# A change to a kernel

A Trainium2 kernel in raw Bass. Each change is traced through the code before it is run; then its result is given, and at the end why.

## The inputs

From the reference program:

~~~python
kernel_name = 'mk_decoder_postln_d1_seqx_r4_4a61b1'
~~~

The reference program's inputs, by name, type and shape:

~~~text
x: float32 [8, 112, 1024]
ctx_4096: float32 [8, 375, 1024]
L0_attn_Wq: float32 [1024, 1024]
L0_attn_Wk: float32 [1024, 1024]
L0_attn_Wv: float32 [1024, 1024]
L0_attn_Wo: float32 [1024, 1024]
L0_ffn_weight: float32 [1024, 1024]
L0_ffn_bias: float32 [1024]
L0_ffn_lora_A: float32 [3, 16, 1024]
L0_ffn_lora_B: float32 [3, 1024, 16]
L0_ffn_lora_start_indices: int32 [4]
~~~

## The kernel

This version passes the check below. Parts that the changes do not touch are left out, as marked.

~~~python
from contextlib import ExitStack
import numpy as np
import concourse.bass as bass
from concourse import mybir
F32 = mybir.dt.float32
F32R = mybir.dt.float32r
I32 = mybir.dt.int32
ALU = mybir.AluOpType
ACT = mybir.ActivationFunctionType
AX = mybir.AxisListType
P = 128
B = 8
S = 112
D = 1024
KT = D // P
HD = 64
PAIRS = D // (2 * HD)
HB = B // 2
HT = HB * S
LK = 375
LKP = LK + 1
CR = 125
CC = LK // CR
R = 16
NA = 3
RA = NA * R
BIAS_ROW = RA
SECOND = 64
EPS = 1e-5
MASKED = -2e9
# ... lines 31 to 36 stand in the diff
NB = 8
A0, X0, W0, S0, F0 = 0, 57344, 114688, 155648, 192000
BASE = 16512
GROUPS = ([(0, 0), (1, 0), (2, 0), (0, 1), (1, 1), (2, 1), (3, 0), (4, 0), (5, 0), (6, 0),
           (3, 1), (4, 1), (5, 1), (6, 1)]
          + [(0, 0), (1, 0), (2, 0), (0, 1), (1, 1), (2, 1)]
          + [(i, n) for i in range(3, TILES) for n in range(2)])
WO = 2 * TILES
FIRST_HALF = 0
TURNS = ["a0", "a1", "a2", "b0", "b1", "a3", "b2", "a4", "a5", "b3", "a6", "b4", "b5", "b6", "b7"]
AT_TURN = {name: q for q, name in enumerate(TURNS)}
LOW = ["A0", "A1"]
def any_yet(n):
# ... lines 50 to 55 stand in the diff
    return slice(i * P, i * P + P)
def segments(i):
    t, out = i * P, []
    while t < i * P + P:
        b, s = divmod(t, S)
# ... lines 61 to 64 left out
def build(nc, x_feat, x_tok, qkv_w, wo_w, ffn_w, ctx_feat, ctx_tok, starts, rotary, causal,
          identity, route, out):
    st = ExitStack()
    with st:
        def at(name, shape, where, dt=F32):
            return nc.alloc_sbuf_tensor_at(name, shape, dt, offset=BASE + where)
        def sem(name):
            return st.enter_context(nc.semaphore(name))
        x1_rows = nc.dram_tensor("x1_rows", [B * S, D], F32, kind="Internal").ap()
# ... lines 74 to 83 left out
        w_mix = at("w_mix", [P, KT, P], W0 + 36864)
        qk = [[at(f"{n}{i}", [P, B, S], S0 + 7168 * i + 3584 * m)
               for m, n in enumerate(("q_feat", "k_feat"))] for i in range(2)]
        v_feat = at("v_feat", [P, B, S], S0 + 14336)
        v_tok = at("v_tok", [S, B, P], S0 + 17920)
        prob = [at(f"prob{i}", [S, HB, S], S0 + 22016 + 1792 * i) for i in range(4)]
# ... lines 90 to 108 stand in the diff
            size = 4
            for n in shape[1:]:
                size *= n
            spot[0] += -size % 32 + size
            return at(name, shape, spot[0] - (-size % 32 + size), dt)
        cprob_t = small("cprob_t", [CR, CC, S])
        ident = small("ident", [P, P])
# ... lines 116 to 121 left out
        sel = small("sel", [RA, B])
# ... lines 123 to 127 left out
        stats = small("stats", [P, 5, 2, 6])
        norm = [small("norm1", [P, TILES, 6]), small("norm2", [S, B, 6]), small("norm3", [P, TILES, 6])]
        ctop = small("ctop", [S, B, 4])
        assert spot[0] <= 212800, spot
        bank = [st.enter_context(nc.psum_tensor(f"bank{i}", [P, 512], F32)) for i in range(8)]
        PROD = bank[0:2]
        TURN = bank[2:4]
        SCORE = bank[4:6]
        HEADS = bank[6]
        GROUP = [bank[0], bank[7], bank[1]] + [bank[g % 2] for g in range(2 * WO - 3)]
        MIX = [bank[5], bank[7]]
        CSCORE = bank[4]
        CTURN = bank[6]
        const_in, warm_set = sem("const_in"), sem("warm_set")
# ... lines 142 to 154 left out
        heads_done, heads_rounded = sem("heads_done"), sem("heads_rounded")
        heads_rest = sem("heads_rest")
        routed, power_set = sem("routed"), sem("power_set")
        wo_in = [sem(f"wo_in{q}") for q in range(2 * NB)]
        wo_rounded, wo_rest = sem("wo_rounded"), sem("wo_rest")
        x_t_in = [sem(f"x_t_in{i}") for i in range(4)]
        group_done, wo_added, wo_stats = sem("group_done"), sem("wo_added"), sem("wo_stats")
        aggr = [sem(f"aggr{n}") for n in range(3)]
        var_set = [sem(f"var_set{n}") for n in range(3)]
# ... lines 164 to 191 stand in the diff
        @block.sync
        def _(sp):
# ... lines 194 to 204 left out
            for s in range(2, PAIRS):
                for w in range(2):
                    sp.wait_ge(w_mixed, 2 * (s - 2) + w + 1)
                    sp.dma_start(w_raw[w][:, :, :], qkv_w[s, w]).then_inc(w_in[w], 16)
                sp.wait_ge(w_rest, 3 * (s - 2) + 3)
# ... lines 210 to 338 stand in the diff
            i = TILES - 1
            for n in range(2):
                sp.wait_ge(last_ready[1 - n], 1)
                cols = slice(HALF * (1 - n), HALF * (1 - n) + HALF)
                sp.dma_start(out_rows[tile_of(i), cols], y_t[i % 3][:, cols]).then_inc(y_out[i % 3], 16)
# ... lines 344 to 347 left out
        def _(pe):
            def project_part(k, w, h, to):
                for a, b in ((w_hi[w], x_hi), (w_hi[w], x_lo), (w_lo[w], x_hi)):
                    last = pe.matmul(to[:, 0:HT], a[:, k, :], b[:, k, HT * h:HT * h + HT],
# ... lines 352 to 354 left out
            def project(w, h, to):
                for k in range(KT):
                    last = project_part(k, w, h, to)
# ... lines 358 to 400 left out
            def step(s, u):
# ... lines 402 to 429 left out
                project(2, 1, PROD[1])
                pe.wait_ge(prob_t_kept, 4 * p + 3)
# ... lines 432 to 438 stand in the diff
                    pe.wait_ge(w0_rest[w], 1)
                pe.wait_ge(x_rest, k + 1)
                for h in range(2):
                    last = project_part(k, w, h, (PROD, SCORE)[w][h])
                    if k == KT - 1:
                        last.then_inc(proj_done, 1)
# ... lines 445 to 493 left out
            def part(of, i, n, k, to, ends=True):
                cols = tile_of(i)
                for a, w in ((act_hi, 0), (act_hi, 1), (act_lo, 0)):
                    last = pe.matmul(to[:, :], a[:, k, cols], weight(of, n, k, w),
# ... lines 498 to 500 left out
            def wait_bank(g):
                before = 0 if g == 3 else g - 2
                if before < WO:
                    pe.wait_ge(wo_added, before + 1)
                else:
                    pe.wait_ge(y_kept, before - WO + 1)
            def wo(i, n):
                g = group_of(i, n, 0)
                wait_bank(g)
                pe.wait_ge(wo_rest, NB * (n + 1))
                for k in range(KT):
                    last = part(0, i, n, k, GROUP[g])
                last.then_inc(group_done, 1)
# ... lines 514 to 527 stand in the diff
                pe.wait_ge(x1_ready, i + 1)
                if q:
                    pe.wait_ge(turn_rest, 2 * q)
                for c in range(2):
                    for k in range(4):
                        f = (4 * c + k) * P
                        last = pe.transpose(TURN[c][:, k * P:k * P + P], x_t[i % 4][:, f:f + P],
                                            ident[:, :])
                    last.then_inc(turned, 1)
            def turn_row(b):
                q = AT_TURN[f"b{b}"]
                pe.wait_ge(x2_ready, b + 1)
                pe.wait_ge(turn_rest, 2 * q)
# ... lines 541 to 547 stand in the diff
                pe.wait_ge(turn_rest, 2 * AT_TURN[f"a{min(b, TILES - 1)}"] + 2)
                if b:
                    pe.wait_ge(cexped, b)
                for j in range(CJ):
                    pe.wait_ge(cf_rest, CJ * b + j + 1)
                    for k in range(CK * j, CK * j + CK):
                        for a, c in ((act_hi, cf_hi), (act_hi, cf_lo), (act_lo, cf_hi)):
                            last = pe.matmul(CSCORE[0:S, 0:LKP], a[:, k, tokens_of(b)], c[:, k, :],
                                             start=(k == 0 and a is act_hi and c is cf_hi),
                                             stop=(k == KT - 1 and a is act_lo))
                    last.then_inc(cscored, 1)
            def turn_cprob(b, low):
# ... lines 560 to 562 left out
                if low:
                    pe.wait_ge(t_added, low)
                for c in range(CC):
                    last = pe.transpose(CTURN[0:CR, c * S:(c + 1) * S],
                                        cprob[:, c * CR:(c + 1) * CR], ident[0:S, 0:S])
                last.then_inc(cturned, 1)
            def cross_mix(b):
# ... lines 570 to 574 left out
                for c in range(CC):
                    pe.wait_ge(ct_in[c], 32 * (b + 1))
                    for n in range(2):
                        last = pe.matmul(MIX[n][0:S, :], cprob_t[:, c, :],
                                         ct[c][:, HALF * n:HALF * n + HALF],
                                         start=(c == 0), stop=(c == CC - 1))
# ... lines 581 to 587 stand in the diff
                    pe.wait_ge(t_added, c)
                to = CTURN
                for k in range(KT):
                    if k == 0:
                        pe.matmul(to[:, 0:2 * S], a_both[:, k, :], act_hi[:, k, cols],
# ... lines 593 to 595 left out
                    if k > 0:
                        last = pe.matmul(to[:, 0:2 * S], a_both[:, k, :], act_hi[:, k, cols],
                                         start=False, stop=(k == KT - 1))
                last.then_inc(t_done, 1)
            for k in range(KT):
                if k == 0:
                    pe.wait_ge(qk_kept, 4 * PAIRS)
                    pe.wait_ge(heads_rest, 2 * PAIRS - 2)
                if k in (0, 4):
                    pe.wait_ge(wo_rest, 4 + k)
# ... lines 606 to 682 left out
        def _(act):
# ... lines 684 to 746 left out
            act.activation(w_hi[0][:, :, :], w_mix0[:, :, :], ACT.Copy).then_inc(w0_rounded[0], 1)
# ... lines 748 to 750 left out
            act.activation(w_hi[1][:, :, :], w_mix[:, :, :], ACT.Copy).then_inc(w0_rounded[1], 1)
# ... lines 752 to 754 left out
            act.activation(w_hi[2][:, :, :], w_raw[2][:, :, :], ACT.Copy).then_inc(w0_rounded[2], 1)
# ... lines 756 to 760 left out
            for s in range(1, PAIRS - 1):
                step(s)
            def round_wo(q):
                n, at_q = divmod(q, NB)
# ... lines 765 to 772 stand in the diff
            exponentials(p, 0)
            exponentials(p, 1)
# ... lines 775 to 793 left out
            for q in range(NB, NB + 4):
                round_wo(q)
            round_heads(s, 1)
            for q in range(NB + 4, 2 * NB):
# ... lines 798 to 809 stand in the diff
                act.activation(x_t[i % 4][:, :], x_t[i % 4][:, :], ACT.Identity,
# ... lines 811 to 817 stand in the diff
                cols, w = (tile_of(i), P) if name[0] == "a" else (tokens_of(i), S)
                for c in range(2):
                    act.wait_ge(turned, 2 * q + c + 1)
                    act.activation(act_hi[:, 4 * c:4 * c + 4, cols],
                                   TURN[c][:, 0:4 * w].rearrange("p (k s) -> p k s", k=4),
                                   ACT.Copy).then_inc(turn_rounded, 1)
            def cross_exp(b):
                act.wait_ge(cshifted, b + 1)
                if b:
                    act.wait_ge(cturned, b)
                act.activation(cprob[:, 0:LK], CSCORE[0:S, 0:LK], ACT.Exp,
                               bias=ctop[:, b, 1:2], accum_out=ctop[:, b, 2:3]).then_inc(cexped, 1)
            def keep_cprob_t(b):
                act.wait_ge(cturned, b + 1)
                if b:
                    act.wait_ge(ct_used, CC * b)
# ... lines 834 to 856 stand in the diff
                act.wait_ge(group_done, f + 1)
# ... lines 858 to 865 stand in the diff
                act.wait_ge(shift_set[2], i + 1)
                act.activation(y_t[i % 3][:, :], y_t[i % 3][:, :], ACT.Identity,
                               bias=norm[2][:, i, 5:6], scale=norm[2][:, i, 4:5]).then_inc(y_ready, 1)
            for m in range(4):
                round_cf(m)
# ... lines 871 to 969 stand in the diff
            norm_y(0)
            round_turned("b7")
# ... lines 972 to 980 left out
            keep_y(TILES - 1, 0)
            norm_y(TILES - 2)
            i = TILES - 1
            act.wait_ge(shift_set[2], i + 1)
            act.activation(y_t[i % 3][:, 0:HALF], y_t[i % 3][:, 0:HALF], ACT.Identity,
# ... lines 986 to 992 stand in the diff
            dve.tensor_tensor(mix[:, :, 0, :], raw[:, :, 0, :], raw[:, :, 1, :], ALU.add)
            dve.tensor_tensor(mix[:, :, 1, :], raw[:, :, 0, :], raw[:, :, 1, :],
                              ALU.subtract).then_inc(w0_mixed[0], 1)
            dve.wait_ge(w0_rounded[0], 1)
            dve.tensor_tensor(w_lo[0][:, :, :], w_mix0[:, :, :],
                              w_hi[0][:, :, :].bitcast(F32), ALU.subtract).then_inc(w0_rest[0], 1)
            for k in range(KT):
                dve.wait_ge(x_rounded, k + 1)
                dve.tensor_tensor(x_lo[:, k, :], x_raw[:, k, :], x_hi[:, k, :].bitcast(F32),
                                  ALU.subtract).then_inc(x_rest, 1)
            dve.wait_ge(w0_rounded[2], 1)
            dve.tensor_tensor(w_lo[2][:, :, :], w_raw[2][:, :, :],
                              w_hi[2][:, :, :].bitcast(F32), ALU.subtract).then_inc(w0_rest[2], 1)
# ... lines 1006 to 1102 left out
            def add_wo(g):
                i, n = GROUPS[g]
                cols, slot = slice(HALF * n, HALF * n + HALF), i % 4
                if n == 0:
                    dve.wait_ge(x_t_in[slot], 32 if i < 4 else 64)
                dve.wait_ge(group_done, g + 1)
                dve.tensor_tensor(x_t[slot][:, cols], GROUP[g][:, :], x_t[slot][:, cols],
                                  ALU.add).then_inc(wo_added, 1)
                dve.wait_ge(wo_added, g + 1)
                dve.bn_stats(stats[:, slot, n, :], x_t[slot][:, cols]).then_inc(wo_stats, 1)
                if n == 1:
                    dve.wait_ge(wo_stats, g + 1)
                    dve.bn_aggr(norm[0][:, i, 0:2], stats[:, slot, :, :]).then_inc(aggr[0], 1)
                    centre(0, i, P)
            def rest_turned(name):
                q, i = AT_TURN[name], int(name[1:])
                cols, w = (tile_of(i), P) if name[0] == "a" else (tokens_of(i), S)
                for c in range(2):
                    ks = slice(4 * c, 4 * c + 4)
                    dve.wait_ge(turn_rounded, 2 * q + c + 1)
                    dve.tensor_tensor(act_lo[:, ks, cols],
                                      TURN[c][:, 0:4 * w].rearrange("p (k s) -> p k s", k=4),
                                      act_hi[:, ks, cols].bitcast(F32),
                                      ALU.subtract).then_inc(turn_rest, 1)
            def cross_top(b):
                dve.wait_ge(cscored, CJ * b + CJ)
                dve.tensor_reduce(ctop[:, b, 0:1], CSCORE[0:S, 0:LK], AX.X,
                                  ALU.max).then_inc(ctopped, 1)
                dve.wait_ge(ctopped, b + 1)
                dve.tensor_scalar(ctop[:, b, 1:2], ctop[:, b, 0:1], -1.0, None,
                                  ALU.mult).then_inc(cshifted, 1)
# ... lines 1134 to 1164 stand in the diff
                    dve.wait_ge(group_done, f + 1)
                    src = GROUP[f][:, :]
                else:
                    dve.wait_ge(y_kept, f - WO + 1)
                    src = y_t[i % 3][:, HALF * n:HALF * n + HALF]
                dve.bn_stats(stats[:, i % 3, n, :], src).then_inc(y_stats, 1)
                if n == 1:
# ... lines 1172 to 1178 stand in the diff
            rest_turned("a1")
            cross_top(0)
            add_wo(7)
            rest_turned("a2")
# ... lines 1183 to 1188 left out
            add_wo(9)
            add_wo(10)
            rest_turned("b1")
            add_row(2)
            rest_turned("a3")
            add_wo(11)
# ... lines 1195 to 1206 stand in the diff
            add_wo(13)
            rest_turned("a5")
# ... lines 1209 to 1239 left out
        def _(pool):
# ... lines 1241 to 1251 left out
            def prepare_w(s):
                for w in range(2):
                    pool.wait_ge(w_in[w], 16 * s + 16)
                    before = 3 * (s - 2) + 2 if w == 0 else 3 * (s - 1) + 1
                    if any_yet(before):
                        pool.wait_ge(w_rest, before)
# ... lines 1258 to 1267 left out
            for s in range(1, PAIRS):
                prepare_w(s)
# ... lines 1270 to 1282 stand in the diff
                v = norm[which][0:width, i, :]
                pool.wait_ge(var_set[which], 2 * i + 2)
                pool.tensor_tensor(v[:, 4:5], v[:, 2:3], minus_half[0:width, :],
                                   ALU.pow).then_inc(rstd_set[which], 1)
                pool.wait_ge(rstd_set[which], i + 1)
# ... lines 1288 to 1371 stand in the diff
def constants():
# ... lines 1373 to 1376 left out
    causal = np.where(np.tril(np.ones((S, S), bool)), 0.0, MASKED).astype(np.float32)
# ... lines 1378 to 1420 left out
~~~

## The check

Each version is built for the chip and then run in the instruction-level simulator with its race detector on. The run must end, and the outputs must be finite and agree with the reference within bounds. A version can fail by a data race, a semaphore race, a deadlock, NaN or inf, wrong values, a read of memory that it has not written, or a refusal by the build. The simulator fills memory that was never written with NaN and refuses most reads of bytes that still belong to an earlier tile. The race detector takes semaphore waits and drains, with what follows from them, as order. Queue order serves between TensorE's matmuls and transposes, except in the row-tile case below; on another engine it does not order a compute instruction's write after an earlier compute instruction's read, whatever the distance. It also counts as data races, when nothing orders them, two engines on one PSUM bank and 32-partition quadrant, reads included; two matmuls from different row tiles of one tiling mode into one bank and quadrant; and two Pool instructions in which different Q7 cores both read or both write the same 16 partitions, the cores being counted from each operand's start partition. A wait on an engine's compute instruction covers its earlier compute instructions. Most reads of SBUF or PSUM bytes last written under another tensor's name are refused, padding included.

## Change 1, to the kernel above

~~~diff
--- before.py
+++ after.py
@@ -31,6 +31,7 @@
 WARM_UP = 6
 SCORE_SCALE = 1.0 / (2.0 * HD ** 0.5)
 TILES = B * S // P
+ROWS = 3
 HALF = D // 2
 CJ = 4
 CK = KT // CJ
@@ -50,6 +51,19 @@
     return n > 0
 def group_of(i, n, ffn):
     return next(g for g in range(WO * ffn, WO * ffn + WO) if GROUPS[g] == (i, n))
+def pieces(b):
+    t, out = b * S, []
+    while t < b * S + S:
+        i, r = divmod(t, P)
+        n = min(P - r, b * S + S - t)
+        out.append((i, r, t - b * S, n))
+        t += n
+    return out
+def rows_in(b, n=None):
+    before = sum(len(pieces(c)) for c in range(b % ROWS, b, ROWS))
+    return 16 * (before + (len(pieces(b)) if n is None else n))
+def copies_of(i):
+    return [(b, n + 1) for b in range(B) for n, piece in enumerate(pieces(b)) if piece[0] == i]
 def tokens_of(b):
     return slice(b * S, b * S + S)
 def tile_of(i):
@@ -90,19 +104,23 @@
         prob_t = [at(f"prob_t{i}", [S, HB, S], S0 + 29184 + 1792 * i) for i in range(4)]
         half_w = [[at(f"wo{n}", [P, NB, 2, HALF], where, F32R) for n, where in enumerate((W0, X0))],
                   [at(f"ffn{n}", [P, NB, 2, HALF], where, F32R) for n, where in enumerate((W0, X0))]]
-        wo_raw = ([at(f"wo_raw{q}", [P, 4, P], F0 + 2048 * q) for q in range(NB)]
-                  + [at(f"wo_raw{NB + q}", [P, 4, P], X0 + 32768 + 2048 * q) for q in range(NB)])
+        wo_raw = [at(f"wo_raw{q}", [P, HALF], F0 + 2048 * q) for q in range(NB)]
+        half_raw = [at(f"half_raw{n}", [P, NB, 2, HALF], where) for n, where in enumerate((W0, X0))]
         cf_hi = at("cf_hi", [P, KT, LKP], X0 + 32768, F32R)
         cf_lo = at("cf_lo", [P, KT, LKP], X0 + 32768 + 12032, F32R)
-        cf_raw = [at(f"cf_raw{i}", [P, CK, LKP], W0 + 32768 + 3008 * i) for i in range(2)]
+        cf_raw = at("cf_raw", [P, KT, LKP], X0 + 32768 + 12032)
         ct = [at(f"ctx_tok{c}", [CR, D], S0 + 4096 * c) for c in range(CC)]
-        row = [at(f"row{i}", [S, D], S0 + 12288 + 4096 * i) for i in range(2)]
-        ff_raw = [at(f"ff_raw{i}", [P, 4, P], S0 + 20480 + 2048 * i) for i in range(3)]
-        a_both = at("a_both", [P, KT, P], S0 + 26624, F32R)
-        cprob = at("cprob", [S, LKP], S0 + 30720)
-        b_low = at("b_low", [P, KT, P], S0 + 32224)
+        row = [at(f"row{i}", [S, D], (S0 + 12288, S0 + 16384, S0 + 30720)[i]) for i in range(ROWS)]
+        a_both = at("a_both", [P, KT, P], S0 + 20480, F32R)
+        a_raw = at("a_raw", [P, KT, P], S0 + 20480)
+        cprob = at("cprob", [S, LKP], S0 + 24576)
+        t_sum = at("t_sum", [RA, 2 * S], S0 + 26080)
+        b_hi = at("b_hi", [P, KT, P], W0 + 32768, F32R)
+        b_lo = at("b_lo", [P, KT, P], W0 + 36864, F32R)
+        b_raw = at("b_raw", [P, KT, P], W0 + 36864)
         x_t = [at(f"x_t{i}", [P, D], F0 + 4096 * i) for i in range(4)]
-        t_low = at("t_low", [P, B * S], F0 + 12288)
+        t_both = at("t_both", [P, B * S], S0 + 27008, F32R)
+        warm = at("warm", [P, HT], F0 + 12288)
         y_t = [at(f"y_t{i}", [P, D], F0 + 4096 * i) for i in range(3)]
         spot = [F0 + 16384]
         def small(name, shape, dt=F32):
@@ -164,28 +182,26 @@
         rstd_set = [sem(f"rstd_set{n}") for n in range(3)]
         shift_set = [sem(f"shift_set{n}") for n in range(3)]
         x1_ready = sem("x1_ready")
-        x1_stored = [sem(f"x1_stored{i}") for i in range(4)]
-        row_in = [sem(f"row_in{i}") for i in range(2)]
+        row_in = [sem(f"row_in{i}") for i in range(ROWS)]
         turned, turn_rounded, turn_rest = sem("turned"), sem("turn_rounded"), sem("turn_rest")
-        cf_in = [sem(f"cf_in{i}") for i in range(2)]
+        cf_in = [sem(f"cf_in{j}") for j in range(CJ)]
         cf_rounded, cf_rest = sem("cf_rounded"), sem("cf_rest")
         ct_in, ct_used = [sem(f"ct_in{c}") for c in range(CC)], sem("ct_used")
         cscored, ctopped, cshifted = sem("cscored"), sem("ctopped"), sem("cshifted")
         cexped, cinverted, cturned = sem("cexped"), sem("cinverted"), sem("cturned")
         cprob_t_kept, cadded, cstats = sem("cprob_t_kept"), sem("cadded"), sem("cstats")
         x2_ready = sem("x2_ready")
-        ff_in = [sem(f"ff_in{i}") for i in range(3)]
+        ff_in = [sem(f"ff_in{u}") for u in range(2 * NB)]
+        a_in, a_rounded, a_rest = sem("a_in"), sem("a_rounded"), sem("a_rest")
         ff_added, ff_rounded, ff_rest = sem("ff_added"), sem("ff_rounded"), sem("ff_rest")
-        b_low_in, low_set = sem("b_low_in"), sem("low_set")
-        t_done, t_part_kept, t_added, t_masked = (sem("t_done"), sem("t_part_kept"),
-                                                  sem("t_added"), sem("t_masked"))
+        b_in, b_rounded, b_rest, low_set = sem("b_in"), sem("b_rounded"), sem("b_rest"), sem("low_set")
+        t_done, t_part_kept, t_added = sem("t_done"), sem("t_part_kept"), sem("t_added")
+        t_rounded, t_rest = sem("t_rounded"), sem("t_rest")
         y_kept, y_stats, y_ready = sem("y_kept"), sem("y_stats"), sem("y_ready")
         last_ready = [sem(f"last_ready{n}") for n in range(2)]
         y_out = [sem(f"y_out{i}") for i in range(3)]
         block = st.enter_context(nc.Block())
         last_s, last_p = PAIRS - 1, PAIRS - 2
-        A_BLOCKS = (8, 9)
-        BLOCKS = [(0, q) for q in range(NB)] + [(2, h) for h in range(2)] + [(1, q) for q in range(NB)]
         def weight(of, n, k, part):
             q, kk = 4 * (k // 4), k % 4
             return half_w[of][n][:, q:q + 4, part, kk * P:kk * P + P]
@@ -210,129 +226,105 @@
                 sp.dma_start(w_raw[2][:, :, :], qkv_w[s, 2]).then_inc(w_in[2], 16)
             def load_wo(n, q):
                 kh, j = divmod(q, 4)
-                sp.dma_start(wo_raw[NB * n + q][:, :, :],
+                to = wo_raw[q][:, :] if n == 0 else half_raw[1][:, q, 1, :]
+                sp.dma_start(to.rearrange("p (k c) -> p k c", k=4),
                              wo_w[4 * n + j, :, 4 * kh:4 * kh + 4, :]).then_inc(wo_in[NB * n + q], 16)
             def load_x(i):
                 if i >= 4:
-                    sp.wait_ge(x1_stored[i - 4], 16)
                     sp.wait_ge(turned, 2 * AT_TURN[f"a{i - 4}"] + 2)
+                    for b, n in copies_of(i - 4):
+                        sp.wait_ge(row_in[b % ROWS], rows_in(b, n))
                 for b, s, r, n in segments(i):
                     sp.dma_start(x_t[i % 4][r:r + n, :],
                                  x_tok[s:s + n, b, :, :].rearrange("s k f -> s (k f)")
                                  ).then_inc(x_t_in[i % 4], 16)
             def load_cf(m):
                 b, j = divmod(m, CJ)
-                if m >= 2:
-                    sp.wait_ge(cf_rest, m - 1)
-                sp.dma_start(cf_raw[m % 2][:, :, :],
+                if b:
+                    sp.wait_ge(cscored, CJ * (b - 1) + j + 1)
+                sp.dma_start(cf_raw[:, CK * j:CK * j + CK, :],
                              ctx_feat[b, j // 2, :, CK * (j % 2):CK * (j % 2) + CK, :]
-                             ).then_inc(cf_in[m % 2], 16)
+                             ).then_inc(cf_in[j], 16)
             def load_ct(b):
                 for c in range(CC):
                     if b:
                         sp.wait_ge(ct_used, CC * (b - 1) + c + 1)
                     sp.dma_start(ct[c][0:S, :], ctx_tok[b, 0:S, c, :]).then_inc(ct_in[c], 16)
                     sp.dma_start(ct[c][S:CR, :], ctx_tok[b, S:CR, c, :]).then_inc(ct_in[c], 16)
-            def store_x1(i):
+            def copy_row(b, which):
+                if b >= ROWS:
+                    sp.wait_ge(turned, 2 * AT_TURN[f"b{b - ROWS}"] + 2)
+                i, r, s, n = pieces(b)[which]
                 sp.wait_ge(x1_ready, i + 1)
-                sp.dma_start(x1_rows[tile_of(i), :], x_t[i % 4][:, :]).then_inc(x1_stored[i % 4], 16)
-            def load_row(b):
-                for i in sorted({(b * S) // P, (b * S + S - 1) // P}):
-                    sp.wait_ge(x1_stored[i % 4], 16 * (i // 4 + 1))
-                if b >= 2:
-                    sp.wait_ge(turned, 2 * AT_TURN[f"b{b - 2}"] + 2)
-                sp.dma_start(row[b % 2][:, :], x1_rows[tokens_of(b), :]).then_inc(row_in[b % 2], 16)
+                sp.dma_start(row[b % ROWS][s:s + n, :], x_t[i % 4][r:r + n, :]
+                             ).then_inc(row_in[b % ROWS], 16)
             def load_ff(u):
-                if u >= 3:
-                    sp.wait_ge(ff_rest, u - 2)
-                n, q = BLOCKS[u]
-                if n == 2:
-                    src = ffn_w[0, :, 4 * q:4 * q + 4, :]
-                else:
-                    kh, j = divmod(q, 4)
-                    src = ffn_w[1 + 4 * n + j, :, 4 * kh:4 * kh + 4, :]
-                sp.dma_start(ff_raw[u % 3][:, :, :], src).then_inc(ff_in[u % 3], 16)
+                n, q = divmod(u, NB)
+                kh, j = divmod(q, 4)
+                sp.wait_ge(group_done, group_of(TILES - 1, n, 0) + 1)
+                sp.dma_start(half_raw[n][:, q, 1, :].rearrange("p (k c) -> p k c", k=4),
+                             ffn_w[1 + 4 * n + j, :, 4 * kh:4 * kh + 4, :]).then_inc(ff_in[u], 16)
             for q in range(NB):
                 load_wo(0, q)
             sp.wait_ge(proj_done, 6 * PAIRS)
             for q in range(NB):
                 load_wo(1, q)
-            load_cf(0)
-            load_cf(1)
+            for m in range(4):
+                load_cf(m)
             for i in range(4):
                 sp.wait_ge(wo_rest, 2 * i + 2)
                 load_x(i)
             sp.wait_ge(heads_done, 2 * PAIRS)
             load_ct(0)
-            for u in range(3):
-                load_ff(u)
-            sp.dma_start(b_low[0:SECOND, :, :],
-                         ffn_w[1:KT + 1, 0:SECOND, KT, :].rearrange("j p c -> p j c")
-                         ).then_inc(b_low_in, 16)
-            for m in range(2, 6):
+            sp.dma_start(a_raw[:, :, :], ffn_w[0, :, 0:KT, :]).then_inc(a_in, 16)
+            sp.dma_start(b_raw[:, :, :], ffn_w[1:KT + 1, :, KT, :].rearrange("j p c -> p j c")
+                         ).then_inc(b_in, 16)
+            copy_row(0, 0)
+            copy_row(1, 0)
+            for m in range(4, 8):
                 load_cf(m)
-            store_x1(0)
-            load_row(0)
-            store_x1(1)
+            copy_row(1, 1)
             load_x(4)
-            store_x1(2)
-            load_row(1)
+            copy_row(2, 0)
             load_x(5)
-            load_cf(6)
-            load_cf(7)
-            load_x(6)
             for m in range(8, 12):
                 load_cf(m)
+            copy_row(2, 1)
             load_ct(1)
             for m in range(12, 16):
                 load_cf(m)
-            load_row(2)
+            copy_row(3, 0)
+            load_x(6)
             load_ct(2)
-            load_cf(16)
-            load_cf(17)
-            load_ff(3)
-            load_ff(4)
-            load_ff(5)
-            store_x1(3)
-            load_row(3)
+            for u in range(4):
+                load_ff(u)
+            copy_row(3, 1)
+            copy_row(4, 0)
+            for m in range(16, 20):
+                load_cf(m)
             load_ct(3)
-            load_ff(6)
-            load_ff(7)
-            load_ff(8)
-            load_cf(18)
-            load_cf(19)
-            load_cf(20)
-            load_cf(21)
-            store_x1(4)
-            load_row(4)
+            for u in range(4, 8):
+                load_ff(u)
+            copy_row(4, 1)
+            copy_row(5, 0)
+            for m in range(20, 24):
+                load_cf(m)
             load_ct(4)
-            load_ff(9)
-            load_ff(10)
-            store_x1(5)
-            load_cf(22)
-            load_cf(23)
-            load_cf(24)
-            load_cf(25)
-            load_row(5)
+            copy_row(5, 1)
+            copy_row(6, 0)
+            for m in range(24, 28):
+                load_cf(m)
             load_ct(5)
-            store_x1(6)
-            load_ff(11)
-            load_ff(12)
-            load_cf(26)
-            load_cf(27)
-            load_cf(28)
-            load_cf(29)
-            load_row(6)
+            for u in range(8, 12):
+                load_ff(u)
+            copy_row(6, 1)
+            copy_row(7, 0)
+            for m in range(28, 32):
+                load_cf(m)
             load_ct(6)
-            load_ff(13)
-            load_ff(14)
-            load_ff(15)
-            load_cf(30)
-            load_cf(31)
-            load_ff(16)
-            load_row(7)
+            for u in range(12, 16):
+                load_ff(u)
             load_ct(7)
-            load_ff(17)
             for i in range(TILES - 1):
                 sp.wait_ge(y_ready, i + 1)
                 sp.dma_start(out_rows[tile_of(i), :], y_t[i % 3][:, :]).then_inc(y_out[i % 3], 16)
@@ -432,7 +424,7 @@
                 turn_v(s, 0)
             pe.wait_ge(warm_set, 1)
             for _ in range(WARM_UP):
-                pe.matmul(bank[7][:, 0:HT], t_low[:, 0:P], t_low[:, 0:HT], start=True, stop=True)
+                pe.matmul(bank[7][:, 0:HT], warm[:, 0:P], warm[:, :], start=True, stop=True)
             for k, w in ([(k, 0) for k in range(4)] + [(k, 1) for k in range(4)]
                          + [(k, w) for k in range(4, KT) for w in range(2)]):
                 if k == 0:
@@ -514,14 +506,15 @@
             def ffn(i, n):
                 g = group_of(i, n, 1)
                 wait_bank(g)
-                pe.wait_ge(ff_rest, NB + (NB + 2) * n)
+                pe.wait_ge(ff_rest, NB + NB * n)
                 pe.wait_ge(turn_rest, 2 * AT_TURN[f"b{i + 1}"] + 2)
                 for k in range(KT):
                     part(1, i, n, k, GROUP[g], ends=False)
-                pe.wait_ge(b_low_in, 16)
-                pe.wait_ge(low_set, 3)
-                pe.wait_ge(t_masked, (i * P + P - 1) // (2 * S) + 1)
-                pe.matmul(GROUP[g][:, :], t_low[:, tile_of(i)], b_low[:, 4 * n:4 * n + 4, :],
+                pe.wait_ge(b_rest, 1)
+                pe.wait_ge(t_rest, 2 * ((i * P + P - 1) // (2 * S)) + 2)
+                pe.matmul(GROUP[g][:, :], t_both[:, tile_of(i)], b_hi[:, 4 * n:4 * n + 4, :],
+                          start=False, stop=False)
+                pe.matmul(GROUP[g][:, :], t_both[:, tile_of(i)], b_lo[:, 4 * n:4 * n + 4, :],
                           start=False, stop=True).then_inc(group_done, 1)
             def turn_tile(i):
                 q = AT_TURN[f"a{i}"]
@@ -541,7 +534,7 @@
                 for c in range(2):
                     for k in range(4):
                         f = (4 * c + k) * P
-                        last = pe.transpose(TURN[c][:, k * S:k * S + S], row[b % 2][:, f:f + P],
+                        last = pe.transpose(TURN[c][:, k * S:k * S + S], row[b % ROWS][:, f:f + P],
                                             ident[0:S, 0:S])
                     last.then_inc(turned, 1)
             def cross_score(b):
@@ -581,7 +574,7 @@
                     last.then_inc(ct_used, 1)
             def low_rank(c, turns):
                 cols = slice(2 * c * S, 2 * c * S + 2 * S)
-                pe.wait_ge(ff_rest, NB + 2)
+                pe.wait_ge(a_rest, 1)
                 pe.wait_ge(turn_rest, 2 * AT_TURN[f"b{2 * c + 1}"] + 2)
                 pe.wait_ge(cprob_t_kept, turns)
                 if c:
@@ -765,8 +758,8 @@
                 act.wait_ge(wo_in[q], 16)
                 act.wait_ge(proj_done, 6 * PAIRS - 2 + (0, 0, 0, 1, 1, 1, 2, 2)[at_q] if n == 0
                             else 6 * PAIRS)
-                act.activation(half_w[0][n][:, at_q, 0, :], wo_raw[q][:, :, :],
-                               ACT.Copy).then_inc(wo_rounded, 1)
+                src = wo_raw[q][:, :] if n == 0 else half_raw[1][:, at_q, 1, :]
+                act.activation(half_w[0][n][:, at_q, 0, :], src, ACT.Copy).then_inc(wo_rounded, 1)
             s, p = last_s, last_p
             round_w(s, 2)
             keep_v_tok(p, 1)
@@ -798,12 +791,8 @@
                 round_wo(q)
             def round_cf(m):
                 b, j = divmod(m, CJ)
-                act.wait_ge(cf_in[m % 2], 16 * (m // 2) + 16)
-                if b:
-                    act.wait_ge(cscored, CJ * (b - 1) + j + 1)
-                else:
-                    act.wait_ge(wo_rest, 2 * NB)
-                act.activation(cf_hi[:, CK * j:CK * j + CK, :], cf_raw[m % 2][:, :, :],
+                act.wait_ge(cf_in[j], 16 * b + 16)
+                act.activation(cf_hi[:, CK * j:CK * j + CK, :], cf_raw[:, CK * j:CK * j + CK, :],
                                ACT.Copy).then_inc(cf_rounded, 1)
             def norm_x1(i):
                 act.wait_ge(shift_set[0], i + 1)
@@ -811,7 +800,7 @@
                                bias=norm[0][:, i, 5:6], scale=norm[0][:, i, 4:5]).then_inc(x1_ready, 1)
             def norm_x2(b):
                 act.wait_ge(shift_set[1], b + 1)
-                act.activation(row[b % 2][:, :], row[b % 2][:, :], ACT.Identity,
+                act.activation(row[b % ROWS][:, :], row[b % ROWS][:, :], ACT.Identity,
                                bias=norm[1][:, b, 5:6], scale=norm[1][:, b, 4:5]).then_inc(x2_ready, 1)
             def round_turned(name):
                 q, i = AT_TURN[name], int(name[1:])
@@ -834,23 +823,24 @@
                 act.activation(cprob_t[:, :, :], CTURN[0:CR, 0:CC * S],
                                ACT.Copy).then_inc(cprob_t_kept, 1)
             def round_ff(u):
-                n, q = BLOCKS[u]
-                if n == 2:
-                    act.wait_ge(ff_in[u % 3], 16 * (u // 3) + 16)
-                    to = a_both[:, 4 * q:4 * q + 4, :]
+                n, q = divmod(u, NB)
+                if q // 4 == n:
+                    act.wait_ge(ff_added, 4 * n + q % 4 + 1)
                 else:
-                    if q // 4 == n:
-                        act.wait_ge(ff_added, 4 * n + q % 4 + 1)
-                    else:
-                        act.wait_ge(ff_in[u % 3], 16 * (u // 3) + 16)
-                    act.wait_ge(group_done, group_of(TILES - 1, n, 0) + 1)
-                    to = half_w[1][n][:, q, 0, :]
-                act.activation(to, ff_raw[u % 3][:, :, :], ACT.Copy).then_inc(ff_rounded, 1)
+                    act.wait_ge(ff_in[u], 16)
+                act.activation(half_w[1][n][:, q, 0, :], half_raw[n][:, q, 1, :],
+                               ACT.Copy).then_inc(ff_rounded, 1)
+            def round_low():
+                act.wait_ge(a_in, 16)
+                act.activation(a_both[:, :, 0:SECOND], a_raw[:, :, 0:SECOND],
+                               ACT.Copy).then_inc(a_rounded, 1)
+                act.wait_ge(b_in, 16)
+                act.activation(b_hi[:, :, :], b_raw[:, :, :], ACT.Copy).then_inc(b_rounded, 1)
             def keep_t_part(c):
-                cols = slice(2 * c * S, 2 * c * S + 2 * S)
                 act.wait_ge(t_done, c + 1)
-                act.wait_ge(low_set, 3)
-                act.activation(t_low[0:RA, cols], CTURN[SECOND:SECOND + RA, 0:2 * S],
+                if c:
+                    act.wait_ge(t_rest, 2 * c)
+                act.activation(t_sum[:, :], CTURN[SECOND:SECOND + RA, 0:2 * S],
                                ACT.Copy).then_inc(t_part_kept, 1)
             def keep_y(i, n):
                 f = group_of(i, n, 1)
@@ -858,8 +848,9 @@
                 if n == 0 and i >= 3:
                     act.wait_ge(y_out[i % 3], 16 * (i // 3))
                 elif n == 0:
-                    act.wait_ge(x1_stored[i], 32)
                     act.wait_ge(turned, 2 * AT_TURN[f"a{i + 4}"] + 2)
+                    for b, n in copies_of(i + 4):
+                        act.wait_ge(row_in[b % ROWS], rows_in(b, n))
                 act.activation(y_t[i % 3][:, HALF * n:HALF * n + HALF], GROUP[f][:, :],
                                ACT.Copy).then_inc(y_kept, 1)
             def norm_y(i):
@@ -871,99 +862,94 @@
             norm_x1(0)
             norm_x1(1)
             round_turned("a0")
+            round_low()
             norm_x1(2)
             round_turned("a1")
+            cross_exp(0)
             round_cf(4)
             round_cf(5)
-            cross_exp(0)
+            keep_cprob_t(0)
+            round_turned("a2")
             round_cf(6)
             round_cf(7)
-            keep_cprob_t(0)
-            round_turned("a2")
+            cross_exp(1)
             round_cf(8)
             round_cf(9)
-            cross_exp(1)
+            keep_cprob_t(1)
+            norm_x2(0)
             round_cf(10)
             round_cf(11)
-            norm_x2(0)
-            keep_cprob_t(1)
+            cross_exp(2)
+            round_turned("b0")
             round_cf(12)
             round_cf(13)
-            cross_exp(2)
-            round_turned("b0")
+            keep_cprob_t(2)
+            norm_x2(1)
             round_cf(14)
             round_cf(15)
-            keep_cprob_t(2)
-            norm_x2(1)
-            round_ff(0)
-            round_ff(1)
-            round_ff(2)
             round_turned("b1")
             norm_x1(3)
             round_turned("a3")
-            round_ff(3)
-            round_ff(4)
-            round_ff(5)
             norm_x2(2)
+            for u in range(4):
+                round_ff(u)
+            cross_exp(3)
+            round_turned("b2")
             round_cf(16)
             round_cf(17)
-            cross_exp(3)
-            round_turned("b2")
             norm_x1(4)
+            keep_cprob_t(3)
+            round_turned("a4")
             round_cf(18)
             round_cf(19)
-            keep_cprob_t(3)
-            round_turned("a4")
-            round_ff(6)
-            round_ff(7)
-            norm_x1(5)
+            cross_exp(4)
+            norm_x2(3)
             round_cf(20)
             round_cf(21)
-            cross_exp(4)
-            norm_x2(3)
-            round_cf(22)
-            round_cf(23)
+            norm_x1(5)
             keep_cprob_t(4)
             round_turned("a5")
             round_turned("b3")
-            round_ff(8)
-            round_ff(9)
+            for u in range(4, 8):
+                round_ff(u)
+            round_cf(22)
+            round_cf(23)
             norm_x1(6)
+            cross_exp(5)
+            norm_x2(4)
             round_cf(24)
             round_cf(25)
-            cross_exp(5)
-            norm_x2(4)
-            round_cf(26)
-            round_cf(27)
             keep_t_part(0)
-            round_ff(10)
-            round_ff(11)
             keep_y(0, 0)
             keep_cprob_t(5)
             round_turned("a6")
             round_turned("b4")
-            round_ff(12)
+            round_cf(26)
+            round_cf(27)
+            round_ff(8)
+            round_ff(9)
+            cross_exp(6)
+            norm_x2(5)
             round_cf(28)
             round_cf(29)
-            cross_exp(6)
-            norm_x2(5)
-            round_cf(30)
-            round_cf(31)
             keep_t_part(1)
-            round_ff(13)
+            round_ff(10)
+            round_ff(11)
             keep_y(1, 0)
             keep_cprob_t(6)
             round_turned("b5")
-            round_ff(14)
-            round_ff(15)
-            round_ff(16)
+            round_cf(30)
+            round_cf(31)
             cross_exp(7)
             norm_x2(6)
             keep_t_part(2)
+            round_ff(12)
+            round_ff(13)
             keep_y(2, 0)
             keep_cprob_t(7)
             round_turned("b6")
-            round_ff(17)
+            round_ff(14)
+            round_ff(15)
             norm_x2(7)
             keep_y(0, 1)
             keep_y(1, 1)
@@ -986,7 +972,7 @@
                            bias=norm[2][:, i, 5:6], scale=norm[2][:, i, 4:5]).then_inc(last_ready[0], 1)
         @block.vector
         def _(dve):
-            dve.memset(t_low[:, 0:HT], 1.0).then_inc(warm_set, 1)
+            dve.memset(warm[:, :], 1.0).then_inc(warm_set, 1)
             dve.wait_ge(w_in[0], 16)
             raw = w_raw[0][:, :, :].rearrange("p k (h t i) -> p (k h) t i", h=2, t=2)
             mix = w_mix0[:, :, :].rearrange("p k (h t i) -> p (k h) t i", h=2, t=2)
@@ -1134,31 +1120,40 @@
             def add_row(b):
                 dve.wait_ge(cexped, b + 1)
                 dve.reciprocal(ctop[:, b, 3:4], ctop[:, b, 2:3]).then_inc(cinverted, 1)
-                dve.wait_ge(row_in[b % 2], 16 * (b // 2) + 16)
+                dve.wait_ge(row_in[b % ROWS], rows_in(b))
                 dve.wait_ge(ct_used, CC * b + CC)
                 dve.wait_ge(cinverted, b + 1)
                 for n in range(2):
                     cols = slice(HALF * n, HALF * n + HALF)
-                    dve.scalar_tensor_tensor(out=row[b % 2][:, cols], in0=MIX[n][0:S, :],
-                                             scalar=ctop[:, b, 3:4], in1=row[b % 2][:, cols],
+                    dve.scalar_tensor_tensor(out=row[b % ROWS][:, cols], in0=MIX[n][0:S, :],
+                                             scalar=ctop[:, b, 3:4], in1=row[b % ROWS][:, cols],
                                              op0=ALU.mult, op1=ALU.add).then_inc(cadded, 1)
                 for n in range(2):
                     cols = slice(HALF * n, HALF * n + HALF)
                     dve.wait_ge(cadded, 2 * b + n + 1)
-                    dve.bn_stats(stats[0:S, 4, n, :], row[b % 2][:, cols]).then_inc(cstats, 1)
+                    dve.bn_stats(stats[0:S, 4, n, :], row[b % ROWS][:, cols]).then_inc(cstats, 1)
                 dve.wait_ge(cstats, 2 * b + 2)
                 dve.bn_aggr(norm[1][:, b, 0:2], stats[0:S, 4, :, :]).then_inc(aggr[1], 1)
                 centre(1, b, S)
             def mask_t(c):
-                cols = slice(2 * c * S, 2 * c * S + 2 * S)
                 dve.wait_ge(t_part_kept, c + 1)
-                dve.tensor_tensor(t_low[0:RA, cols], CTURN[0:RA, 0:2 * S], t_low[0:RA, cols],
+                dve.tensor_tensor(t_sum[:, :], CTURN[0:RA, 0:2 * S], t_sum[:, :],
                                   ALU.add).then_inc(t_added, 1)
+                dve.wait_ge(low_set, 2)
                 dve.wait_ge(t_added, c + 1)
-                dve.tensor_tensor(t_low[0:RA, cols].rearrange("p (b s) -> p b s", b=2),
-                                  t_low[0:RA, cols].rearrange("p (b s) -> p b s", b=2),
-                                  sel[:, 2 * c:2 * c + 2].unsqueeze(2).broadcast_to([RA, 2, S]),
-                                  ALU.mult).then_inc(t_masked, 1)
+                for h in range(2):
+                    cols = tokens_of(2 * c + h)
+                    dve.tensor_scalar(t_both[0:RA, cols], t_sum[:, h * S:h * S + S],
+                                      sel[:, 2 * c + h:2 * c + h + 1], None,
+                                      ALU.mult).then_inc(t_rounded, 1)
+                for h in range(2):
+                    cols = tokens_of(2 * c + h)
+                    dve.wait_ge(t_rounded, 2 * c + h + 1)
+                    dve.scalar_tensor_tensor(out=t_both[SECOND:SECOND + RA, cols],
+                                             in0=t_sum[:, h * S:h * S + S],
+                                             scalar=sel[:, 2 * c + h:2 * c + h + 1],
+                                             in1=t_both[0:RA, cols].bitcast(F32),
+                                             op0=ALU.mult, op1=ALU.subtract).then_inc(t_rest, 1)
             def measure_y(i, n):
                 f = group_of(i, n, 1)
                 if i == TILES - 1 and n == 1:
@@ -1172,7 +1167,12 @@
                     dve.wait_ge(y_stats, f - WO + 1)
                     dve.bn_aggr(norm[2][:, i, 0:2], stats[:, i % 3, :, :]).then_inc(aggr[2], 1)
                     centre(2, i, P)
-            for g in range(6):
+            for g in range(3):
+                add_wo(g)
+            dve.wait_ge(heads_done, 2 * PAIRS)
+            dve.memset(t_both[32:SECOND, :].bitcast(F32), 1.0).then_inc(low_set, 1)
+            dve.memset(t_both[SECOND:P, :].bitcast(F32), 0.0).then_inc(low_set, 1)
+            for g in range(3, 6):
                 add_wo(g)
             rest_turned("a0")
             add_wo(6)
@@ -1195,12 +1195,6 @@
             cross_top(3)
             rest_turned("b2")
             add_wo(12)
-            dve.wait_ge(x1_stored[3], 16)
-            dve.wait_ge(turned, 2 * AT_TURN["a3"] + 2)
-            dve.memset(t_low[32:SECOND, :], 1.0).then_inc(low_set, 1)
-            dve.memset(t_low[SECOND:P, :], 0.0).then_inc(low_set, 1)
-            dve.wait_ge(heads_done, 2 * PAIRS)
-            dve.memset(b_low[SECOND:P, :, :], 0.0).then_inc(low_set, 1)
             rest_turned("a4")
             add_row(3)
             cross_top(4)
@@ -1270,13 +1264,14 @@
             def rest_wo(q):
                 n, at_q = divmod(q, NB)
                 pool.wait_ge(wo_rounded, q + 1)
-                pool.tensor_tensor(half_w[0][n][:, at_q, 1, :], wo_raw[q][:, :, :],
+                src = wo_raw[q][:, :] if n == 0 else half_raw[1][:, at_q, 1, :]
+                pool.tensor_tensor(half_w[0][n][:, at_q, 1, :], src,
                                    half_w[0][n][:, at_q, 0, :].bitcast(F32),
                                    ALU.subtract).then_inc(wo_rest, 1)
             def rest_cf(m):
                 j = m % CJ
                 pool.wait_ge(cf_rounded, m + 1)
-                pool.tensor_tensor(cf_lo[:, CK * j:CK * j + CK, :], cf_raw[m % 2][:, :, :],
+                pool.tensor_tensor(cf_lo[:, CK * j:CK * j + CK, :], cf_raw[:, CK * j:CK * j + CK, :],
                                    cf_hi[:, CK * j:CK * j + CK, :].bitcast(F32),
                                    ALU.subtract).then_inc(cf_rest, 1)
             def power(which, i, width):
@@ -1288,84 +1283,82 @@
                 pool.tensor_tensor(v[:, 5:6], v[:, 3:4], v[:, 4:5],
                                    ALU.mult).then_inc(shift_set[which], 1)
             def add_one(u):
-                n, q = BLOCKS[u]
-                pool.wait_ge(ff_in[u % 3], 16 * (u // 3) + 16)
-                pool.tensor_tensor(ff_raw[u % 3][:, q % 4, :], ff_raw[u % 3][:, q % 4, :], ident[:, :],
-                                   ALU.add).then_inc(ff_added, 1)
+                n, q = divmod(u, NB)
+                block = half_raw[n][:, q, 1, P * (q % 4):P * (q % 4) + P]
+                pool.wait_ge(ff_in[u], 16)
+                pool.tensor_tensor(block, block, ident[:, :], ALU.add).then_inc(ff_added, 1)
             def rest_ff(u):
-                n, q = BLOCKS[u]
+                n, q = divmod(u, NB)
                 pool.wait_ge(ff_rounded, u + 1)
-                if n == 2:
-                    ks = slice(4 * q, 4 * q + 4)
-                    pool.tensor_tensor(a_both[:, ks, SECOND:P], ff_raw[u % 3][:, :, SECOND:P],
-                                       a_both[:, ks, SECOND:P].bitcast(F32),
-                                       ALU.subtract).then_inc(ff_rest, 1)
-                else:
-                    pool.tensor_tensor(half_w[1][n][:, q, 1, :], ff_raw[u % 3][:, :, :],
-                                       half_w[1][n][:, q, 0, :].bitcast(F32),
-                                       ALU.subtract).then_inc(ff_rest, 1)
+                pool.tensor_tensor(half_w[1][n][:, q, 1, :], half_raw[n][:, q, 1, :],
+                                   half_w[1][n][:, q, 0, :].bitcast(F32),
+                                   ALU.subtract).then_inc(ff_rest, 1)
+            def rest_low():
+                pool.wait_ge(a_rounded, 1)
+                pool.tensor_tensor(a_both[:, :, SECOND:P], a_raw[:, :, SECOND:P],
+                                   a_both[:, :, 0:SECOND].bitcast(F32),
+                                   ALU.subtract).then_inc(a_rest, 1)
+                pool.wait_ge(b_rounded, 1)
+                pool.tensor_tensor(b_lo[:, :, :], b_raw[:, :, :], b_hi[:, :, :].bitcast(F32),
+                                   ALU.subtract).then_inc(b_rest, 1)
             pool.wait_ge(power_set, 1)
             for q in range(2 * NB):
                 rest_wo(q)
-            for m in range(4):
+            rest_cf(0)
+            rest_cf(1)
+            power(0, 0, P)
+            rest_cf(2)
+            rest_cf(3)
+            power(0, 1, P)
+            rest_low()
+            power(0, 2, P)
+            for m in range(4, 8):
                 rest_cf(m)
-            for i in range(3):
-                power(0, i, P)
-            add_one(0)
-            add_one(1)
-            add_one(2)
-            for m in range(4, 12):
-                rest_cf(m)
+            rest_cf(8)
+            rest_cf(9)
             power(1, 0, S)
-            for m in range(12, 16):
+            for m in range(10, 14):
                 rest_cf(m)
             power(1, 1, S)
-            rest_ff(0)
-            rest_ff(1)
-            rest_ff(2)
+            rest_cf(14)
+            rest_cf(15)
             power(0, 3, P)
-            add_one(3)
-            rest_ff(3)
-            rest_ff(4)
-            rest_ff(5)
             power(1, 2, S)
+            for u in range(4):
+                add_one(u)
+            for u in range(4):
+                rest_ff(u)
             rest_cf(16)
+            rest_cf(17)
             power(0, 4, P)
-            for m in range(17, 20):
-                rest_cf(m)
-            rest_ff(6)
-            rest_ff(7)
+            rest_cf(18)
+            rest_cf(19)
+            power(1, 3, S)
+            rest_cf(20)
+            rest_cf(21)
             power(0, 5, P)
-            rest_cf(20)
-            power(1, 3, S)
-            for m in range(21, 24):
+            for u in range(4, 8):
+                rest_ff(u)
+            rest_cf(22)
+            rest_cf(23)
+            power(0, 6, P)
+            power(1, 4, S)
+            for m in range(24, 28):
                 rest_cf(m)
             rest_ff(8)
             rest_ff(9)
-            power(0, 6, P)
-            rest_cf(24)
-            rest_cf(25)
-            power(1, 4, S)
-            rest_cf(26)
-            rest_cf(27)
+            power(1, 5, S)
+            rest_cf(28)
+            rest_cf(29)
             rest_ff(10)
             rest_ff(11)
-            rest_ff(12)
-            rest_cf(28)
-            rest_cf(29)
-            power(1, 5, S)
             rest_cf(30)
             rest_cf(31)
-            rest_ff(13)
-            add_one(14)
-            rest_ff(14)
-            add_one(15)
-            rest_ff(15)
-            add_one(16)
-            rest_ff(16)
             power(1, 6, S)
-            add_one(17)
-            rest_ff(17)
+            for u in range(12, 16):
+                add_one(u)
+            for u in range(12, 16):
+                rest_ff(u)
             power(1, 7, S)
             for i in range(TILES):
                 power(2, i, P)
~~~

### Trace

1. The diff in order.
 - Constants: `ROWS = 3`, `pieces`, `rows_in`, `copies_of`.
 - Layout: `half_raw` over `half_w`, `cf_raw` over `cf_lo`, three `row` buffers, `a_raw` over `a_both`, `t_sum`, `t_both`, `b_hi`, `b_lo`, `b_raw`, `warm`.
 - Semaphores: `x1_stored` is removed; `row_in`, `cf_in` and `ff_in` are resized; `a_*`, `b_*`, `t_rounded` and `t_rest` are added.
 - SP: `copy_row` replaces the DRAM round trip; loads are reordered.
 - PE: `ffn` uses two F32R matmuls with `t_both`; `low_rank` waits on `a_rest`.
 - ACT: `round_cf`, `round_ff`, `round_low`, `keep_t_part`, `keep_y`.
 - DVE: `add_row`, `mask_t`, two memsets of `t_both`.
 - Pool: in-place `rest_*`, `add_one`.

2. Layout in bytes. In S0: `ct` 0..12288, rows at 12288 and 16384, `a_both` 20480..24576, `cprob` 24576..26080, `t_sum` 26080..26976, `t_both` 27008..30592, row 2 30720..34816, under 36352. In W0: half weights end at 32768, `b_hi` at 36864, `b_lo` at 40960, the region's end. In X0: `cf_hi` 32768..44800, `cf_lo` 44800..56832, under 57344. Nothing live at the same time overlaps.

3. Old owners. Are `prob`, `prob_t` and `v_tok` still read when `t_both`, row 2 and `a_raw` are written? SP waits `heads_done, 2 * PAIRS` before those DMAs, and DVE waits the same before its memsets. `b_raw` and `cf_raw` follow `proj_done, 6 * PAIRS`, so projection operands there are finished. These close.

4. `cf_raw` in place. For b = 1, j = 0, `load_cf(4)` waits `cscored` 1, so PE has finished with piece 0 of both parts. ACT waits `cf_in[0]` 32 and writes `cf_hi`; Pool waits `cf_rounded` 5 and writes `cf_lo` over the bytes it reads elementwise. At m = 31, `cf_in[3]` needs 128, and eight loads supply it. Each read name was the last name written.

5. Half weights. `half_raw[1][:, q, 1, :]` is loaded, rounded to part 0, then replaced by the remainder through `half_w`. For the second layer `load_ff(u)` waits `group_done` for the last tile of half n. Each `ff_in[u]` receives exactly 16 once. `add_one` is ordered before `round_ff` by `ff_added`, or by `ff_in` where q // 4 != n, as those blocks get no identity.

6. Low rank. `a_both[:, :, SECOND:P]` is `a_raw` second half minus the rounded first half. The previous code took the remainder of the second half, which only serves if A stands in both halves, so the new form agrees. `b_raw` now brings rows 64..127 where zeros stood; the host lines are left out, so whether B is repeated there cannot be settled. `mask_t` writes rows 0..47 after `low_set` 2 and rows 64..111 after `t_rounded`. Reuse of `t_sum` by ACT waits `t_rest` 2c. Start partitions 0, 32 and 64 are legal, and row 48 keeps 1.0 for the bias.

7. Row copies. `pieces(0)` is (0,0,0,112); `pieces(1)` is (0,112,0,16), (1,0,16,96); `pieces(4)` is (3,64,0,64), (4,0,64,48); `pieces(7)` is (6,16,0,112). Full counts: b0 16, b3 48, b6 80; b1 32, b4 64, b7 80; b2 32, b5 64. `add_row` waits these totals, which match.

8. Does `load_x(4)` wait safely? `copies_of(0)` gives (0,1) and (1,1), so it waits `row_in[1]` at 16. Before it SP has issued both `copy_row(1, 0)` and `copy_row(1, 1)`, each adding 16 to `row_in[1]`, and nothing waited on the first. The Trainium skill's page "DMA: Bandwidth & Descriptors" says that DMA completion is not FIFO per issuing engine, and that two in-flight DMAs sharing a semaphore can fill each other's count. So 16 can come partly from the second copy while the first still reads `x_t[0]`. This is a real weakness; whether the detector accounts for one queue's increments as ordered is not shown.

9. `keep_y` loses the DRAM wait and gains `for b, n in copies_of(i + 4):`. The function's own parameter is `n`. Is it still used afterwards? The next statement writes `y_t[i % 3][:, HALF * n:HALF * n + HALF]` from `GROUP[f]`, where `f` was computed before the loop.

10. By hand: `copies_of(4)` visits b = 4, whose second piece has i = 4, giving (4, 2), then b = 5, whose first piece has i = 4, giving (5, 1). After the loop n = 1. Thus `keep_y(0, 0)` puts the first half's result in columns 512..1023 of `y_t[0]`. `copies_of(5)` ends with (6, 1) and `copies_of(6)` with (7, 1), so `keep_y(1, 0)` and `keep_y(2, 0)` do likewise. For i >= 3 the loop does not run and n stays right.

11. The consumer: `measure_y(0, 0)` waits `y_kept` and takes `src = y_t[i % 3][:, HALF * n:HALF * n + HALF]` with its own n = 0, columns 0..511. Those bytes at F0 were last written as `x_t[0]`, by tile 4's load, add and `norm_x1(4)`. No instruction has written them as `y_t[0]`. The second `keep_y(0, 1)` only rewrites columns 512..1023. The read is refused on every schedule. Were it allowed, the first half of tiles 0 to 2 would hold normalised x1 values instead of the feed-forward result.

12. Does anything hang before that? `keep_y(0, 0)` waits `turned` for a4 and the row counts `row_in[1]` 64 and `row_in[2]` 48. SP issues `copy_row(4, 1)` and `copy_row(5, 0)` earlier than the late feed-forward loads, so both are reached.

13. Weighing: the shadowed `n` in `keep_y` is certain and ends in a `bn_stats` read of `y_t[0]` bytes still belonging to `x_t[0]`. The partial count on `row_in[1]` comes earlier in time and could be reported as a semaphore race, but that depends on how same-queue increments are treated. The forecast is a refused read of another tensor's bytes, with the semaphore race second.

Verdict before the run: it reads memory that it has not written, or goes out of bounds (chance of passing: 3 in 100).

### Result

The version failed with a semaphore race.

~~~text
SemaphoreRace: SP (I-252) waits for semaphore $184 row_in1 >= 16, which can be met by SP (I-238) (incremented it to 16) and also by SP (I-248) (incremented it to 32): on hardware the wait may pass after either.
~~~

## Trying a fix

Step 8 names the reported fault: I-252 is the `row_in1 >= 16` wait in `load_x(4)`, I-238 `copy_row(1, 0)` and I-248 `copy_row(1, 1)`. Each copy needs the earlier counts first. Steps 9 to 11 name the shadowed `n`, mended too.

~~~diff
--- before.py
+++ after.py
@@ -256,4 +256,6 @@
                     sp.wait_ge(turned, 2 * AT_TURN[f"b{b - ROWS}"] + 2)
                 i, r, s, n = pieces(b)[which]
+                if rows_in(b, which):
+                    sp.wait_ge(row_in[b % ROWS], rows_in(b, which))
                 sp.wait_ge(x1_ready, i + 1)
                 sp.dma_start(row[b % ROWS][s:s + n, :], x_t[i % 4][r:r + n, :]
@@ -850,6 +852,6 @@
                 elif n == 0:
                     act.wait_ge(turned, 2 * AT_TURN[f"a{i + 4}"] + 2)
-                    for b, n in copies_of(i + 4):
-                        act.wait_ge(row_in[b % ROWS], rows_in(b, n))
+                    for b, which in copies_of(i + 4):
+                        act.wait_ge(row_in[b % ROWS], rows_in(b, which))
                 act.activation(y_t[i % 3][:, HALF * n:HALF * n + HALF], GROUP[f][:, :],
                                ACT.Copy).then_inc(y_kept, 1)
~~~

Every copy now follows all earlier increments of its semaphore, so `row_in1` at 16 means `copy_row(1, 0)`, and the partial counts in `keep_y` (48 on `row_in[2]`, for one) are unambiguous. Each added wait is for copies already issued, so it adds no cycle. Renaming keeps the column half. The risks are a late deadlock in the reordered queues and the unseen rows 64 to 127 of B; neither looks likely. Chance of passing: 77 in 100.

The patched version passed the check.

The run confirms the patch, though it was not run on a chip: each further piece now waits for the earlier ones' full count. It cures the race and gives up the overlap of the two copies of rows 1, 4, 5 and 6, with SP's later loads held behind the first. For b = 4 that is more order than any partial wait needs. For b = 2 and 3 it adds none, since `load_x(5)` and `load_x(6)` already wait on SP for the same count before the second copy is issued. Before first pieces from b = 3 on it repeats the `turned` wait's order. The renaming was not tested alone.

## Why change 1 failed

Where DMAs raise one semaphore by 16 each, for a wait for at least a count, an increment not counted is safe only when it is ordered after the wait or after the increments that were counted. The check takes semaphore waits and drains as order, and SP's issue order of two copies is neither. Before the change each row came in by one load on `row_in[b % 2]`, and the next load there waited for `turned` of row b - 2; refilling `x_t` waited for `x1_stored`, one store per tile.

The data could also go wrong on a chip. The DMA page says that the engines of a DMA finish independently and that two DMAs in flight on one semaphore can fill each other's count. `load_x(4)` could then overwrite rows 112 to 127 of `x_t[0]` while they are still being copied. The other loads issued between make the window narrow; this was not run.

The trace in hindsight. Step 8 reached the cause, with the right copies, semaphore and count, then left it open: "whether the detector accounts for one queue's increments as ordered is not shown". The check takes semaphore waits and drains, with what follows from them, as order, and the page cited in that step denies completion order per issuing engine. That settled it.

Step 13 then ranked the read of `y_t[0]` first. `load_x(4)` refills `x_t[0]` for tile 4, and `keep_y(0, 0)` waits for tile 4 to be turned, so the faulty wait always precedes it.

Steps 9 to 11 hold by the code: `for b, n in copies_of(i + 4)` leaves n = 1 in the failing version. The refusal they predict was never run, since the patched version renames the loop variable together with the repair of the race.

To carry over. When a change lets several DMAs raise one semaphore, list the increments that can be outstanding at each wait; a wait for less than their full sum is a race, even when one engine issues them all in order, unless the rest are ordered after the wait or after the increments it counts.
